# A change to a kernel

A Trainium2 kernel in Tile for eight cores. Each change is traced through the code before it is run; then its result is given, and at the end why.

## The inputs

From the reference program:

~~~python
kernel_name = 'mk_prb_d1_jaxref_r8_18aa20'
~~~

The reference program's inputs, by name, type and shape, before any split over the cores:

~~~text
L0_attn_x: bfloat16 [2, 1024, 256]
L0_attn_wq_down: bfloat16 [256, 192]
L0_attn_wq_nope: bfloat16 [192, 2048]
L0_attn_wq_rope: bfloat16 [192, 1024]
L0_attn_wkv_down: bfloat16 [256, 64]
L0_attn_wv_up: bfloat16 [64, 3072]
L0_attn_wk_nope: bfloat16 [64, 2048]
L0_attn_wk_rope: bfloat16 [64, 1024]
L0_attn_wo: bfloat16 [3072, 256]
L0_ffn_gate_w: bfloat16 [32, 256]
L0_ffn_w_gate_proj: bfloat16 [32, 96, 256]
L0_ffn_w_up_proj: bfloat16 [32, 96, 256]
L0_ffn_w_down_proj: bfloat16 [32, 256, 96]
~~~

## The kernel

This version passes the check below.

~~~python
import numpy as np
import ml_dtypes
import concourse.bass as bass
import concourse.tile as tile
from concourse import mybir
from concourse.kernels.custom_comms.mesh import tile_mesh_allgather_device, tile_mesh_alltoall_device
BF = mybir.dt.bfloat16
F32 = mybir.dt.float32
ACT = mybir.ActivationFunctionType
ALU = mybir.AluOpType
AX = mybir.AxisListType
ET = mybir.EngineType
G4 = ("core_b", "hbm")
CORES = [list(range(8))]
def input_shard_spec():
    return {
        "L0_attn_x": ("core_a", None, None),
        "L0_attn_wq_nope": (None, G4),
        "L0_attn_wq_rope": (None, G4),
        "L0_attn_wv_up": (None, G4),
        "L0_attn_wk_nope": (None, G4),
        "L0_attn_wk_rope": (None, G4),
        "L0_attn_wo": (G4, None),
        "L0_ffn_w_gate_proj": (G4, None, None),
        "L0_ffn_w_up_proj": (G4, None, None),
        "L0_ffn_w_down_proj": (G4, None, None),
    }
def _tables():
    inv = 1.0 / 10000.0 ** (np.arange(0, 64, 2, dtype=np.float32) / np.float32(64))
    fr = np.outer(np.arange(1024, dtype=np.float32), inv).astype(np.float32)
    c = np.cos(fr).T
    s = np.sin(fr).T
    cos = np.concatenate([c, c, c, c], 0)
    sin = np.concatenate([-s, s, -s, s], 0)
    return cos.astype(ml_dtypes.bfloat16), sin.astype(ml_dtypes.bfloat16)
def _consts():
    k = np.zeros((128, 288), np.float32)
    k[:, 0:128] = np.eye(128)
    k[:, 128:256] = 0.25 * np.eye(128)
    for r in range(8):
        for p in range(16):
            k[r * 16 + p, 256 + (r // 4) * 16 + p] = 1.0
    return k.astype(ml_dtypes.bfloat16)
def kernel(tc, ins, outs):
    nc = tc.nc
    out = outs[0]
    x = ins["L0_attn_x"]
    SCALE = 1.0 / 192.0**0.5
    RLO, RHI = 1e-30, 1e25
    cos_np, sin_np = _tables()
    cos_d = nc.inline_tensor(cos_np, name="ropecos")
    sin_d = nc.inline_tensor(sin_np, name="ropesin")
    k_d = nc.inline_tensor(_consts(), name="kconsts")
    with (
        tc.tile_pool(name="cst", bufs=1) as cp,
        tc.tile_pool(name="wrk", bufs=3) as wp,
        tc.tile_pool(name="pss", bufs=2, space=bass.MemoryType.PSUM) as psS,
        tc.tile_pool(name="psa", bufs=2, space=bass.MemoryType.PSUM) as psA,
        tc.tile_pool(name="psb", bufs=2, space=bass.MemoryType.PSUM) as psB,
        nc.allow_non_contiguous_dma(reason="weight layouts"),
    ):
        def big():
            return psS.tile([128, 1024], F32, name="s")
        def pa(dt=F32):
            return psA.tile([128, 512 if dt == F32 else 1024], dt, name="a")
        def pb(dt=F32):
            return psB.tile([128, 512 if dt == F32 else 1024], dt, name="b")
        xs = cp.tile([128, 8, 256], BF, name="xs")
        xv = x[0].rearrange("(j p) c -> p j c", p=128)
        nc.sync.dma_start(out=xs[:, 0:4, :], in_=xv[:, 0:4, :])
        nc.sync.dma_start(out=xs[:, 4:8, :], in_=xv[:, 4:8, :])
        kc = cp.tile([128, 288], BF, name="kc")
        nc.scalar.dma_start(out=kc[:], in_=k_d[:, :])
        ident = kc[:, 0:128]
        qident = kc[:, 128:256]
        sel = kc[:, 256:288]
        wqd = cp.tile([128, 2, 192], BF, name="wqd")
        nc.scalar.dma_start(out=wqd[:], in_=ins["L0_attn_wq_down"].rearrange("(h c) r -> c h r", c=128))
        wkn = cp.tile([64, 512], BF, name="wkn")
        nc.gpsimd.dma_start(out=wkn[:], in_=ins["L0_attn_wk_nope"][:, :])
        gw = cp.tile([32, 256], BF, name="gw")
        nc.gpsimd.dma_start(out=gw[:], in_=ins["L0_ffn_gate_w"][:, :])
        wqn = cp.tile([96, 2, 512], BF, name="wqn")
        nc.scalar.dma_start(out=wqn[:], in_=ins["L0_attn_wq_nope"].rearrange("(h r) n -> r h n", r=96))
        wg = cp.tile([128, 6, 256], BF, name="wg")
        wu = cp.tile([128, 6, 256], BF, name="wu")
        nc.sync.dma_start(out=wg[:], in_=ins["L0_ffn_w_gate_proj"].rearrange("e i c -> (e i) c").rearrange("(p k) c -> p k c", k=6))
        wqr = cp.tile([96, 2, 256], BF, name="wqr")
        nc.sync.dma_start(out=wqr[:], in_=ins["L0_attn_wq_rope"].rearrange("(h r) n -> r h n", r=96))
        wkvd = cp.tile([128, 2, 2, 64], BF, name="wkvd")
        nc.sync.dma_start(out=wkvd[:, :, 0, :], in_=ins["L0_attn_wkv_down"].rearrange("(h c) r -> c h r", c=128))
        wkr = cp.tile([64, 256], BF, name="wkr")
        nc.gpsimd.dma_start(out=wkr[:], in_=ins["L0_attn_wk_rope"][:, :])
        nc.sync.dma_start(out=wu[:], in_=ins["L0_ffn_w_up_proj"].rearrange("e i c -> (e i) c").rearrange("(p k) c -> p k c", k=6))
        cosT = cp.tile([128, 1024], BF, name="cosT")
        sinT = cp.tile([128, 1024], BF, name="sinT")
        nc.sync.dma_start(out=cosT[:], in_=cos_d[:, :])
        nc.sync.dma_start(out=sinT[:], in_=sin_d[:, :])
        wd = cp.tile([128, 2, 8, 96], BF, name="wd")
        for hh in range(2):
            nc.sync.dma_start(out=wd[:, hh, :, :], in_=ins["L0_ffn_w_down_proj"][:, hh * 128:(hh + 1) * 128, :].rearrange("e c i -> c e i"))
        wvu = cp.tile([64, 768], BF, name="wvu")
        nc.gpsimd.dma_start(out=wvu[:], in_=ins["L0_attn_wv_up"][:, :])
        wo = cp.tile([96, 8, 256], BF, name="wo")
        nc.sync.dma_start(out=wo[:], in_=ins["L0_attn_wo"].rearrange("(n d) c -> d n c", d=96))
        eps = cp.tile([128, 8], F32, name="eps")
        nc.gpsimd.memset(eps[:], 1e-5)
        mhalf = cp.tile([128, 8], F32, name="mhalf")
        nc.gpsimd.memset(mhalf[:], -0.5)
        va = cp.tile([128, 8, 65], BF, name="va")
        nc.gpsimd.memset(va[:, :, 64:65], 1.0)
        pid = nc.vector.partition_id()
        loc0 = nc.vector.snap((pid % 4) * 8)
        st = cp.tile([128, 8, 6], F32, name="st")
        mv = cp.tile([128, 8, 2], F32, name="mv")
        rstd = cp.tile([128, 8], F32, name="rstd")
        nbias = cp.tile([128, 8], F32, name="nbias")
        xn = cp.tile([128, 8, 256], BF, name="xn")
        xnT = cp.tile([128, 2, 1024], BF, name="xnT")
        wqdT = cp.tile([96, 2, 256], BF, name="wqdT")
        gwT = cp.tile([128, 2, 32], BF, name="gwT")
        wknT = cp.tile([128, 4, 64], BF, name="wknT")
        chT = cp.tile([128, 4, 256], BF, name="chT")
        bq = cp.tile([128, 2, 2, 2, 64], BF, name="bq")
        wqrP = cp.tile([128, 2, 256], BF, name="wqrP")
        wkrP = cp.tile([64, 4, 2, 32], BF, name="wkrP")
        wkrS = cp.tile([64, 2, 2, 32], BF, name="wkrS")
        wqrS = cp.tile([128, 2, 128], BF, name="wqrS")
        wgT = cp.tile([128, 6, 2, 2, 128], BF, name="wgT")
        wgTf = wgT[:].rearrange("p a b k e -> p (a b k) e")
        wdT = cp.tile([128, 6, 256], BF, name="wdT")
        wvT = cp.tile([96, 2, 4, 64], BF, name="wvT")
        wvo = cp.tile([128, 2, 256], BF, name="wvo")
        latT = cp.tile([128, 1024], BF, name="latT")
        KT = cp.tile([128, 4, 1024], BF, name="KT")
        QT = cp.tile([128, 4, 1024], BF, name="QT")
        hT = cp.tile([128, 6, 1024], BF, name="hT")
        wexp = cp.tile([128, 1024], BF, name="wexp")
        vcopy = lambda o, i: nc.vector.tensor_copy(out=o, in_=i)
        acopy = lambda o, i: nc.scalar.copy(o, i)
        with tc.manual_schedule(engines={ET.PE, ET.Activation, ET.Pool, ET.DVE}):
            def bn(j):
                nc.vector.bn_stats(out=st[:, j, :], in_=xs[:, j, :])
            def ag(j):
                nc.vector.bn_aggr(out=mv[:, j, :], in_=st[:, j, :])
            def rs_(hf):
                sl = slice(4 * hf, 4 * hf + 4)
                nc.gpsimd.tensor_tensor(out=rstd[:, sl], in0=mv[:, sl, 1], in1=eps[:, sl], op=ALU.add)
                nc.gpsimd.tensor_tensor(out=rstd[:, sl], in0=rstd[:, sl], in1=mhalf[:, sl], op=ALU.pow)
            def xtrans(hf, ev):
                pt = pa(BF)
                for ch in range(2):
                    for jj in range(4):
                        nc.tensor.transpose(pt[:, ch * 512 + jj * 128: ch * 512 + (jj + 1) * 128], xn[:, 4 * hf + jj, ch * 128:(ch + 1) * 128], ident)
                ev(xnT[:, :, hf * 512:(hf + 1) * 512], pt[:].rearrange("p (a b) -> p a b", a=2))
            blocks = [(w, ch, k) for k in range(6) for w in range(2) for ch in range(2)]
            def wtrans(n0, ev):
                pt = pb(BF)
                for n in range(8):
                    w, ch, k = blocks[n0 + n]
                    nc.tensor.transpose(pt[:, n * 128:(n + 1) * 128], (wg, wu)[w][:, k, ch * 128:(ch + 1) * 128], ident)
                ev(wgTf[:, n0:n0 + 8, :], pt[:].rearrange("p (a b) -> p a b", a=8))
            def wdtrans(k0, nk, ev):
                pt = pb(BF)
                for k in range(nk):
                    for hh in range(2):
                        nc.tensor.transpose(pt[:, k * 256 + hh * 128:k * 256 + (hh + 1) * 128], wd[:, hh, :, :].rearrange("p e (i k) -> p (e i) k", k=6)[:, :, k0 + k], ident)
                ev(wdT[:, k0:k0 + nk, :], pt[:, 0:nk * 256].rearrange("p (a b) -> p a b", a=nk))
            junk = cp.tile([128, 512], BF, name="junk")
            nc.vector.memset(junk[:], 0.0)
            pj = big()
            for i in range(9):
                nc.tensor.matmul(pj[:, 0:512], junk[:, 0:128], junk[:], start=True, stop=True)
            bn(0)
            bn(1)
            for j in range(2, 8):
                ag(j - 2)
                bn(j)
                if j == 5:
                    rs_(0)
            ag(6)
            ag(7)
            rs_(1)
            nc.gpsimd.tensor_copy(out=wkvd[:, :, 1, :], in_=wkvd[:, :, 0, :])
            for j in range(2):
                wv_ = wkr[:].rearrange("p (h f j) -> p h f j", h=4, j=2)[:, :, :, j]
                nc.gpsimd.tensor_copy(out=wkrP[:, :, j, :], in_=wv_)
                nc.gpsimd.tensor_copy(out=wkrS[:, :, 1 - j, :], in_=wv_[:, 0:2, :])
            ptw = pb(BF)
            for ch in range(2):
                for q in range(2):
                    nc.tensor.transpose(ptw[0:96, (q * 2 + ch) * 128:(q * 2 + ch + 1) * 128], wqd[:, ch, q * 96:(q + 1) * 96], ident)
            acopy(wqdT[:].rearrange("p a b -> p (a b)"), ptw[0:96, 0:512])
            ptn = pa(BF)
            for h in range(4):
                nc.tensor.transpose(ptn[:, h * 64: (h + 1) * 64], wkn[:, h * 128:(h + 1) * 128], ident[0:64, 0:64])
            for ch in range(2):
                nc.tensor.transpose(ptn[:, 256 + ch * 32: 256 + ch * 32 + 32], gw[:, ch * 128:(ch + 1) * 128], ident[0:32, 0:32])
            acopy(wknT[:].rearrange("p a b -> p (a b)"), ptn[:, 0:256])
            acopy(gwT[:].rearrange("p a b -> p (a b)"), ptn[:, 256:320])
            for hf in range(2):
                for j in range(4 * hf, 4 * hf + 4):
                    nc.vector.tensor_scalar(xn[:, j, :], xs[:, j, :], mv[:, j, 0:1], rstd[:, j:j + 1], ALU.subtract, ALU.mult)
            pc = big()
            for h in range(4):
                for q in range(2):
                    nc.tensor.matmul(pc[:, h * 256:(h + 1) * 256], wqn[:, q, h * 128:(h + 1) * 128], wqdT[:, q, :], start=q == 0, stop=q == 1)
            acopy(chT[:], pc[:].rearrange("p (a b) -> p a b", a=4))
            xtrans(0, acopy)
            xtrans(1, vcopy)
            pr = pb()
            for ch in range(2):
                for q in range(2):
                    nc.tensor.matmul(pr[:, ch * 256:(ch + 1) * 256], wqdT[:, q, ch * 128:(ch + 1) * 128], wqr[:, q, :], start=q == 0, stop=q == 1)
            for j in range(2):
                acopy(wqrP[:].rearrange("p a (h j f) -> p (a h) j f", h=4, j=2)[:, :, j, :],
                      pr[:].rearrange("p (ah f j) -> p ah f j", ah=8, j=2)[:, :, :, j])
                vcopy(wqrS[:].rearrange("p a (h j f) -> p a h j f", h=2, j=2)[:, :, :, 1 - j, :],
                      pr[:].rearrange("p (a h f j) -> p a h f j", a=2, h=4, j=2)[:, :, 0:2, :, j])
        with tc.manual_schedule(engines={ET.Pool}):
            pb_ = pa()
            for h in range(4):
                for ch in range(2):
                    o = ch * 256 + (h // 2) * 128 + (1 - h % 2) * 64
                    nc.tensor.matmul(pb_[:, o:o + 64], chT[:, h, ch * 128:(ch + 1) * 128], wknT[:, h, :], start=True, stop=True)
            def unit(u):
                J, k = 1 - u // 6, u % 6
                js = slice(J * 512, (J + 1) * 512)
                pg = pa()
                pu = pb()
                for ch in range(2):
                    nc.tensor.matmul(pg[:], wgT[:, k, 0, ch, :], xnT[:, ch, js], start=ch == 0, stop=ch == 1)
                for ch in range(2):
                    nc.tensor.matmul(pu[:], wgT[:, k, 1, ch, :], xnT[:, ch, js], start=ch == 0, stop=ch == 1)
                th = wp.tile([128, 512], F32, name="th", bufs=3)
                sg = wp.tile([128, 512], BF, name="sg", bufs=3)
                uw = wp.tile([128, 512], BF, name="uw", bufs=8)
                nc.scalar.activation(th[:], pg[:], ACT.Tanh, scale=0.5)
                nc.vector.scalar_tensor_tensor(out=sg[:], in0=th[:], scalar=1.0, in1=pg[:], op0=ALU.add, op1=ALU.mult)
                nc.vector.tensor_tensor(out=uw[:], in0=pu[:], in1=sg[:], op=ALU.mult)
                (nc.vector if u > 9 else nc.gpsimd).tensor_tensor(out=hT[:, k, js], in0=uw[:], in1=wexp[:, js], op=ALU.mult)
            pk = big()
            pl = pa()
            for J in range(2):
                for ch in range(2):
                    nc.tensor.matmul(pk[:, J * 512:(J + 1) * 512], wkvd[:, ch, :, :].rearrange("p a b -> p (a b)"), xnT[:, ch, J * 512:(J + 1) * 512], start=ch == 0, stop=ch == 1)
            for j in range(8):
                for ch in range(2):
                    nc.tensor.matmul(pl[:, j * 32:(j + 1) * 32], xnT[:, ch, j * 128:(j + 1) * 128], gwT[:, ch, :], start=ch == 0, stop=ch == 1)
            wtrans(0, acopy)
            lg = cp.tile([128, 8, 32], F32, name="lg")
            vcopy(lg[:].rearrange("p a b -> p (a b)"), pl[:, 0:256])
            acopy(latT[:], pk[:])
            acopy(bq[:].rearrange("p a b c d -> p (a b c d)"), pb_[:])
            ropes = {}
            def rope_start(which, pair, t2eng=None):
                pp = big()
                for J in range(2):
                    o = pp[:, J * 512:(J + 1) * 512]
                    if which == "k":
                        nc.tensor.matmul(o, wkrP[:, 2 * pair:2 * pair + 2, :, :].rearrange("p a b c -> p (a b c)"), latT[0:64, J * 512:(J + 1) * 512], start=True, stop=True)
                    else:
                        for ch in range(2):
                            nc.tensor.matmul(o, wqrP[:, ch, pair * 128:(pair + 1) * 128], xnT[:, ch, J * 512:(J + 1) * 512], start=ch == 0, stop=ch == 1)
                raw = wp.tile([128, 1024], BF, name="raw")
                acopy(raw[:], pp[:])
                sw = wp.tile([128, 1024], BF, name="sw")
                for a in range(4 if pair else 0):
                    b = a ^ 1
                    nc.sync.dma_start(out=sw[b * 32:(b + 1) * 32, :], in_=raw[a * 32:(a + 1) * 32, :])
                t2 = wp.tile([128, 1024], BF, name="t2")
                ropes[which, pair] = (raw, sw, t2)
            def rope_sw(which):
                pp = big()
                for J in range(2):
                    o = pp[:, J * 512:(J + 1) * 512]
                    if which == "k":
                        nc.tensor.matmul(o, wkrS[:].rearrange("p a b c -> p (a b c)"), latT[0:64, J * 512:(J + 1) * 512], start=True, stop=True)
                    else:
                        for ch in range(2):
                            nc.tensor.matmul(o, wqrS[:, ch, :], xnT[:, ch, J * 512:(J + 1) * 512], start=ch == 0, stop=ch == 1)
                raw, sw, t2 = ropes[which, 0]
                ropes[which, 0] = (raw, pp, t2)
            def rope_t2(which, pair, eng):
                raw, sw, t2 = ropes[which, pair]
                eng.tensor_tensor(out=t2[:], in0=sw[:], in1=sinT[:], op=ALU.mult)
            def rope_mul(which, pair):
                raw, sw, t2 = ropes[which, pair]
                t1 = wp.tile([128, 1024], BF, name="t1")
                nc.vector.tensor_tensor(out=t1[:], in0=raw[:], in1=cosT[:], op=ALU.mult)
                ropes[which, pair] = (t1, sw, t2)
            def rope_end(which, pair):
                dst = KT if which == "k" else QT
                t1, sw, t2 = ropes[which, pair]
                for q in range(2):
                    s = slice(q * 64, (q + 1) * 64)
                    nc.vector.tensor_tensor(out=dst[s, 2 * pair + q, :], in0=t1[s, :], in1=t2[s, :], op=ALU.add)
            def qabs(pair):
                pp = big()
                for J in range(2):
                    for ch in range(2):
                        nc.tensor.matmul(pp[:, J * 512:(J + 1) * 512], bq[:, ch, pair, :, :].rearrange("p a b -> p (a b)"), xnT[:, ch, J * 512:(J + 1) * 512], start=ch == 0, stop=ch == 1)
                acopy(QT[64:128, 2 * pair, :], pp[64:128, :])
                acopy(QT[0:64, 2 * pair + 1, :], pp[0:64, :])
            def latcopy(h, eng):
                lo = 64 if h % 2 == 0 else 0
                eng.tensor_copy(out=KT[lo:lo + 64, h, :], in_=latT[lo:lo + 64, :])
            top = cp.tile([128, 8, 8], F32, name="top")
            for j in range(8):
                nc.vector.max(out=top[:, j, :], in_=lg[:, j, :])
            lgl = cp.tile([128, 8, 8], F32, name="lgl")
            vcopy(lgl[:], lg[:, :, bass.ds(loc0, 8)])
            dt_ = cp.tile([128, 8, 16], F32, name="dt_")
            mx = top[:, :, 0:1].broadcast_to([128, 8, 8])
            nc.vector.tensor_tensor(out=dt_[:, :, 0:8], in0=top[:], in1=mx, op=ALU.subtract)
            nc.vector.tensor_tensor(out=dt_[:, :, 8:16], in0=lgl[:], in1=mx, op=ALU.subtract)
            ex = cp.tile([128, 8, 16], F32, name="ex")
            nc.scalar.activation(ex[:], dt_[:], ACT.Exp)
            rope_start("q", 0)
            rope_sw("q")
            msk = cp.tile([128, 8, 8], F32, name="msk")
            nc.vector.tensor_tensor(out=msk[:], in0=lgl[:], in1=top[:, :, 7:8].broadcast_to([128, 8, 8]), op=ALU.is_ge)
            latcopy(0, nc.vector)
            sm = cp.tile([128, 8], F32, name="sm")
            nc.vector.tensor_reduce(out=sm[:], in_=ex[:, :, 0:8], axis=AX.X, op=ALU.add)
            nc.vector.tensor_tensor(out=msk[:], in0=msk[:], in1=ex[:, :, 8:16], op=ALU.mult)
            nc.vector.reciprocal(out=sm[:], in_=sm[:])
            latcopy(1, nc.gpsimd)
            latcopy(2, nc.gpsimd)
            latcopy(3, nc.gpsimd)
            nc.vector.scalar_tensor_tensor(out=msk[:], in0=msk[:], scalar=0.5, in1=sm[:].unsqueeze(2).broadcast_to([128, 8, 8]), op0=ALU.mult, op1=ALU.mult)
            wrep = cp.tile([128, 64, 16], BF, name="wrep")
            vcopy(wrep[:], msk[:].rearrange("p a b -> p (a b)").unsqueeze(2).broadcast_to([128, 64, 16]))
            wtrans(8, acopy)
            rope_t2("q", 0, nc.vector)
            rope_mul("q", 0)
            rope_start("k", 0)
            pt = pa(BF)
            for j in range(8):
                nc.tensor.transpose(pt[:, j * 128:(j + 1) * 128], wrep[:, j * 8:(j + 1) * 8, :].rearrange("p a b -> p (a b)"), ident)
            acopy(wexp[:], pt[:])
            rope_sw("k")
            rope_t2("k", 0, nc.vector)
            wtrans(16, acopy)
            rope_mul("k", 0)
            qabs(0)
            rope_end("k", 0)
            pv = pa()
            for i in range(8):
                for ch in range(2):
                    nc.tensor.matmul(pv[:, i * 64:(i + 1) * 64], xnT[:, ch, i * 128:(i + 1) * 128], wkvd[:, ch, 0, :], start=ch == 0, stop=ch == 1)
            acopy(va[:, :, 0:64], pv[:].rearrange("p (a b) -> p a b", a=8))
            groups = {
                "B": [[(0, 0), (1, 256), (2, 512), (3, 768)]],
                "J": [[(0, 0), (1, 512)], [(2, 0), (3, 512)], [(4, 0), (5, 512), (7, 896)], [(6, 0)]],
            }
            T0 = {"A": 0, "B": 256, "J": 512}
            TN = {"A": 2, "B": 2, "J": 4}
            loc = {}
            pcs = {}
            ctxn = {}
            cT = {}
            po = {}
            part = {}
            rsall = cp.tile([128, 32], F32, name="rsall")
            rscol = {"J": 0, "B": 16, "A": 24}
            def mask(P, off):
                nc.gpsimd.affine_select(out=P[:, off:off + 128], in_=P[:, off:off + 128], pattern=[[1, 128]], compare_op=ALU.is_ge, fill=0.0, base=0, channel_multiplier=-1)
            def smm(ps, blk, h, i, off):
                t0 = max(T0[blk], 128 * i)
                w = T0[blk] + 128 * TN[blk] - t0
                nc.tensor.matmul(ps[:, off:off + w], KT[:, h, i * 128:(i + 1) * 128], QT[:, h, t0:t0 + w], start=True, stop=True)
                return t0, off + w
            def scores(blk, h, g):
                ps = big()
                P = wp.tile([128, 1024], BF, name="P", bufs=12)
                tot = 0
                for i, off in groups[blk][g]:
                    t0, e = smm(ps, blk, h, i, off)
                    loc[blk, h, i] = (P, off, t0)
                    tot = max(tot, e)
                nc.scalar.activation(P[:, 0:tot], ps[:, 0:tot], ACT.Exp, scale=SCALE)
                for i, off in groups[blk][g]:
                    if 128 * i >= T0[blk]:
                        mask(P, off)
            def scoresA(pair):
                ps = big()
                P = wp.tile([128, 1024], BF, name="P", bufs=12)
                for q in range(2):
                    for i, off in ((0, q * 512), (1, q * 512 + 256)):
                        t0, e = smm(ps, "A", 2 * pair + q, i, off)
                        loc["A", 2 * pair + q, i] = (P, off, t0)
                nc.scalar.activation(P[:].rearrange("p (q s) -> p q s", q=2)[:, :, 0:384], ps[:].rearrange("p (q s) -> p q s", q=2)[:, :, 0:384], ACT.Exp, scale=SCALE)
                for q in range(2):
                    mask(P, q * 512)
                    mask(P, q * 512 + 256)
            def pvmm(blk, h, jjs):
                if (blk, h) not in pcs:
                    pcs[blk, h] = pa()
                pc = pcs[blk, h]
                for jj in jjs:
                    j = T0[blk] // 128 + jj
                    for i in range(j + 1):
                        P, off, t0 = loc[blk, h, i]
                        o = off + 128 * j - t0
                        nc.tensor.matmul(pc[:, jj * 65:jj * 65 + 65], P[:, o:o + 128], va[:, i, :], start=i == 0, stop=i == j)
            def norm(blk, h):
                n = TN[blk]
                if blk not in ctxn:
                    ctxn[blk] = cp.tile([128, n, 256], BF, name="ctxn" + blk)
                    cT[blk] = cp.tile([128, 2, n * 128], BF, name="cT" + blk)
                pcv = pcs[blk, h][:, 0:n * 65].rearrange("p (a b) -> p a b", a=n)
                c0 = rscol[blk] + h * n
                rs = rsall[:, c0:c0 + n]
                nc.vector.reciprocal(out=rs, in_=pcv[:, :, 64])
                nc.vector.tensor_tensor(out=ctxn[blk][:, :, h * 64:(h + 1) * 64], in0=pcv[:, :, 0:64], in1=rs.unsqueeze(2).broadcast_to([128, n, 64]), op=ALU.mult)
            def ctxT(blk, pair):
                n = TN[blk]
                pt = pa(BF)
                for jj in range(n):
                    nc.tensor.transpose(pt[:, jj * 128:(jj + 1) * 128], ctxn[blk][:, jj, pair * 128:(pair + 1) * 128], ident)
                vcopy(cT[blk][:, pair, :], pt[:, 0:n * 128])
            def tailA():
                pc = big()
                pcv = pc[:].rearrange("p (h j b) -> p h j b", h=4, j=2)
                rs = rsall[:, 24:32].rearrange("p (h j) -> p h j", h=4)
                ctxn["A"] = cp.tile([128, 2, 256], BF, name="ctxnA")
                cT["A"] = cp.tile([128, 2, 256], BF, name="cTA")
                cv = ctxn["A"][:].rearrange("p j (h c) -> p h j c", h=4)
                for hp in range(2):
                    for h in (2 * hp, 2 * hp + 1):
                        for j in range(2):
                            for i in range(j + 1):
                                P, off, t0 = loc["A", h, i]
                                o = off + 128 * j - t0
                                nc.tensor.matmul(pcv[:, h, j, 0:65], P[:, o:o + 128], va[:, i, :], start=i == 0, stop=i == j)
                    sl = slice(2 * hp, 2 * hp + 2)
                    nc.vector.reciprocal(out=rs[:, sl, :], in_=pcv[:, sl, :, 64])
                    nc.vector.tensor_tensor(out=cv[:, sl, :, :], in0=pcv[:, sl, :, 0:64], in1=rs[:, sl, :].unsqueeze(3).broadcast_to([128, 2, 2, 64]), op=ALU.mult)
                okr = cp.tile([128, 32], F32, name="okr")
                okn = cp.tile([128, 1], F32, name="okn")
                part["A"] = cp.tile([128, 516], BF, name="partA")
                nc.vector.tensor_scalar(okr[:], rsall[:], RLO, None, ALU.is_ge)
                nc.vector.scalar_tensor_tensor(out=okr[:], in0=rsall[:], scalar=RHI, in1=okr[:], op0=ALU.is_le, op1=ALU.mult)
                nc.vector.tensor_reduce(out=okn[:], in_=okr[:], axis=AX.X, op=ALU.add)
                nc.vector.tensor_scalar(part["A"][:, 512:516], okn[:].broadcast_to([128, 4]), -1.0, 32.0, ALU.mult, ALU.add)
                pt = pa(BF)
                for hp in range(2):
                    for jj in range(2):
                        nc.tensor.transpose(pt[:, hp * 256 + jj * 128:hp * 256 + (jj + 1) * 128], ctxn["A"][:, jj, hp * 128:(hp + 1) * 128], ident)
                    vcopy(cT["A"][:, hp, :], pt[:, hp * 256:(hp + 1) * 256])
            def down(blk, jp):
                po[blk, jp] = pb()
                t0 = T0[blk] // 128 + 2 * jp
                nc.tensor.matmul(po[blk, jp][:], qident, xs[:, t0:t0 + 2, :].rearrange("p a b -> p (a b)"), start=True, stop=False)
                for q in range(2):
                    for k in range(6):
                        nc.tensor.matmul(po[blk, jp][:, q * 256:(q + 1) * 256], hT[:, k, (t0 + q) * 128:(t0 + q + 1) * 128], wdT[:, k, :], start=False, stop=False)
            def proj(blk, pair):
                for jj in range(TN[blk]):
                    nc.tensor.matmul(po[blk, jj // 2][:, (jj % 2) * 256:(jj % 2 + 1) * 256], cT[blk][:, pair, jj * 128:(jj + 1) * 128], wvo[:, pair, :], start=False, stop=pair == 1 and jj % 2 == 1)
            def evac(blk):
                n = TN[blk]
                if blk not in part:
                    part[blk] = cp.tile([128, n * 256], BF, name="part" + blk)
                if n == 4:
                    acopy(part[blk][:, 0:512], po[blk, 0][:])
                    vcopy(part[blk][:, 512:1024], po[blk, 1][:])
                else:
                    acopy(part[blk][:, 0:256], po[blk, 0][:, 0:256])
                    vcopy(part[blk][:, 256:512], po[blk, 0][:, 256:512])
            got = {}
            red = {}
            every = {}
            XW = {"J": 1024, "B": 512, "A": 516}
            def send(blk):
                if blk not in got:
                    got[blk] = cp.tile([128, XW[blk]], BF, name="got" + blk)
                tile_mesh_alltoall_device(tc, got[blk][:], part[blk][:], "R (S p) f -> S (R p) f", replica_groups=CORES, stream=blk)
            def reduce(blk):
                n = TN[blk]
                xw = XW[blk]
                if blk not in red:
                    red[blk] = cp.tile([32, xw], BF, name="red" + blk)
                    every[blk] = cp.tile([128, 2, xw], BF, name="every" + blk)
                hw = n * 128
                for q in range(2):
                    e = xw if q else hw
                    ps = pa()
                    nc.tensor.matmul(ps[0:32, 0:e - q * hw], sel, got[blk][:, q * hw:e], start=True, stop=True)
                    (vcopy if q else acopy)(red[blk][:, q * hw:e], ps[0:32, 0:e - q * hw])
                tile_mesh_allgather_device(tc, every[blk][:], red[blk][:], "R (b p) f -> S (R p) b f", {"b": 2}, replica_groups=CORES, stream=blk)
                for b in range(2):
                    (nc.scalar if b and blk == "A" else nc.sync).dma_start(out=out[b, T0[blk]:T0[blk] + 128 * n, :].rearrange("(j p) c -> p j c", p=128), in_=every[blk][:, b, 0:n * 256].rearrange("p (j c) -> p j c", j=n))
            def exact_attention():
                Qf = QT[:].rearrange("p h t -> p (h t)")
                Kf = KT[:].rearrange("p h t -> p (h t)")
                with tc.For_i(0, 4, 1) as h:
                    for j in range(8):
                        blk = "A" if j < 2 else "B" if j < 4 else "J"
                        jj = j - T0[blk] // 128
                        w = 128 * (j + 1)
                        ps = big()
                        for s0 in range(0, w, 512):
                            e = min(w, s0 + 512)
                            nc.tensor.matmul(ps[:, s0:e], Qf[:, bass.ds(h * 1024 + j * 128, 128)], Kf[:, bass.ds(h * 1024 + s0, e - s0)], start=True, stop=True)
                        sc = wp.tile([128, 1024], F32, name="sc", bufs=2)
                        vcopy(sc[:, 0:w], ps[:, 0:w])
                        nc.gpsimd.affine_select(out=sc[:, j * 128:w], in_=sc[:, j * 128:w], pattern=[[-1, 128]], compare_op=ALU.is_ge, fill=-3.4e38, base=0, channel_multiplier=1)
                        mx_ = wp.tile([128, 1], F32, name="mx_")
                        nc.vector.tensor_reduce(out=mx_[:], in_=sc[:, 0:w], axis=AX.X, op=ALU.max)
                        nc.vector.tensor_scalar(sc[:, 0:w], sc[:, 0:w], mx_[:], None, ALU.subtract)
                        P = wp.tile([128, 1024], BF, name="P", bufs=12)
                        nc.scalar.activation(P[:, 0:w], sc[:, 0:w], ACT.Exp, scale=SCALE)
                        pt = pa(BF)
                        for i in range(j + 1):
                            nc.tensor.transpose(pt[:, i * 128:(i + 1) * 128], P[:, i * 128:(i + 1) * 128], ident)
                        PT = wp.tile([128, 1024], BF, name="P", bufs=12)
                        vcopy(PT[:, 0:w], pt[:, 0:w])
                        pc = pa()
                        for i in range(j + 1):
                            nc.tensor.matmul(pc[:, 0:65], PT[:, i * 128:(i + 1) * 128], va[:, i, :], start=i == 0, stop=i == j)
                        ri = wp.tile([128, 1], F32, name="ri")
                        nc.vector.reciprocal(out=ri[:], in_=pc[:, 64:65])
                        nc.vector.tensor_scalar(ctxn[blk][:, jj, bass.ds(h * 64, 64)], pc[:, 0:64], ri[:], None, ALU.mult)
                for blk in ("J", "B", "A"):
                    ctxT(blk, 0)
                    ctxT(blk, 1)
                    for jp in range(TN[blk] // 2):
                        down(blk, jp)
                    proj(blk, 0)
                    proj(blk, 1)
                    evac(blk)
                    send(blk)
                    reduce(blk)
            def wvprep1():
                pt = pb(BF)
                for h in range(4):
                    for q in range(2):
                        nc.tensor.transpose(pt[0:96, (q * 4 + h) * 64:(q * 4 + h + 1) * 64], wvu[:, h * 192 + q * 96:h * 192 + (q + 1) * 96], ident[0:64, 0:64])
                vcopy(wvT[:].rearrange("p q h l -> p (q h l)"), pt[0:96, 0:512])
            def wvprep2():
                pw = pa()
                for h in range(4):
                    for q in range(2):
                        nc.tensor.matmul(pw[(h % 2) * 64:(h % 2) * 64 + 64, (h // 2) * 256:(h // 2 + 1) * 256], wvT[:, q, h, :], wo[:, 2 * h + q, :], start=q == 0, stop=q == 1)
                acopy(wvo[:].rearrange("p a b -> p (a b)"), pw[:])
            rope_end("q", 0)
            wvprep1()
            wdtrans(0, 4, acopy)
            fill = {
                (0, 1): [lambda: rope_start("q", 1), lambda: rope_t2("q", 1, nc.gpsimd)],
                (0, 2): [lambda: rope_mul("q", 1)],
                (0, 3): [lambda: rope_start("k", 1), lambda: rope_t2("k", 1, nc.gpsimd)],
                (1, 0): [lambda: rope_mul("k", 1), lambda: wdtrans(4, 2, acopy)],
                (1, 1): [lambda: qabs(1)],
                (1, 2): [lambda: rope_end("q", 1)],
                (1, 3): [lambda: rope_end("k", 1)],
                (2, 1): [wvprep2],
            }
            fu = {(0, 0): 0, (0, 1): 1, (0, 2): 2, (0, 3): 3, (1, 0): 4, (1, 2): 5, (1, 3): 6, (2, 0): 7, (2, 2): 8, (2, 3): 9, (3, 0): 10, (3, 2): 11}
            for h in range(4):
                for g in range(4):
                    scores("J", h, g)
                    if h > 0 and g == 1:
                        pvmm("J", h - 1, [0, 1])
                    if h > 0 and g == 2:
                        pvmm("J", h - 1, [2, 3])
                        norm("J", h - 1)
                    for f in fill.get((h, g), []):
                        f()
                    if (h, g) in fu:
                        unit(fu[h, g])
                if h == 2:
                    ctxT("J", 0)
            scores("B", 0, 0)
            pvmm("J", 3, [0, 1])
            scores("B", 1, 0)
            pvmm("J", 3, [2, 3])
            norm("J", 3)
            down("J", 0)
            scores("B", 2, 0)
            down("J", 1)
            ctxT("J", 1)
            proj("J", 0)
            scores("B", 3, 0)
            proj("J", 1)
            evac("J")
            send("J")
            for h in range(4):
                if h % 2 == 0:
                    scoresA(h // 2)
                pvmm("B", h, [0, 1])
                norm("B", h)
            ctxT("B", 0)
            ctxT("B", 1)
            reduce("J")
            tailA()
            down("B", 0)
            proj("B", 0)
            proj("B", 1)
            evac("B")
            send("B")
            down("A", 0)
            proj("A", 0)
            proj("A", 1)
            evac("A")
            send("A")
            reduce("B")
            reduce("A")
        ones = cp.tile([128, 1], BF, name="ones")
        nc.gpsimd.memset(ones[:], 1.0)
        pf = pb()
        nc.tensor.matmul(pf[0:1, 0:2], ones[:], every["A"][:, :, 512], start=True, stop=True)
        bad = cp.tile([1, 1], mybir.dt.int32, name="bad")
        badf = cp.tile([1, 1], F32, name="badf")
        nc.vector.tensor_reduce(out=badf[:], in_=pf[0:1, 0:2], axis=AX.X, op=ALU.add)
        vcopy(bad[:], badf[:])
        nbad = nc.values_load(bad[:], skip_runtime_bounds_check_because="only compared with zero, never used as an address")
        with tc.If(nbad > 0):
            exact_attention()
~~~

## The check

Each version is built for the chip and then run in the instruction-level simulator with its race detector on. The run must end, and the outputs must be finite and agree with the reference within bounds. A version can fail by a data race, a semaphore race, a deadlock, NaN or inf, wrong values, a read of memory that it has not written, or a refusal by the build. The simulator fills memory that was never written with NaN and refuses most reads of bytes that still belong to an earlier tile. Tile gives a tile its slot at its first write; tiles of one tag take their slots in the order in which the code first writes them, while other ready work may be reordered; a deadlock over slots is found when the kernel is built.

## Change 1, to the kernel above

~~~diff
--- before.py
+++ after.py
@@ -217,7 +217,7 @@
                       pr[:].rearrange("p (ah f j) -> p ah f j", ah=8, j=2)[:, :, :, j])
                 vcopy(wqrS[:].rearrange("p a (h j f) -> p a h j f", h=2, j=2)[:, :, :, 1 - j, :],
                       pr[:].rearrange("p (a h f j) -> p a h f j", a=2, h=4, j=2)[:, :, 0:2, :, j])
-        with tc.manual_schedule(engines={ET.Pool}):
+        with tc.manual_schedule(engines={ET.SP}):
             pb_ = pa()
             for h in range(4):
                 for ch in range(2):
@@ -456,9 +456,11 @@
                 for q in range(2):
                     for k in range(6):
                         nc.tensor.matmul(po[blk, jp][:, q * 256:(q + 1) * 256], hT[:, k, (t0 + q) * 128:(t0 + q + 1) * 128], wdT[:, k, :], start=False, stop=False)
-            def proj(blk, pair):
-                for jj in range(TN[blk]):
-                    nc.tensor.matmul(po[blk, jj // 2][:, (jj % 2) * 256:(jj % 2 + 1) * 256], cT[blk][:, pair, jj * 128:(jj + 1) * 128], wvo[:, pair, :], start=False, stop=pair == 1 and jj % 2 == 1)
+            def proj(blk, jp):
+                for pair in range(2):
+                    for q in range(2):
+                        jj = 2 * jp + q
+                        nc.tensor.matmul(po[blk, jp][:, q * 256:(q + 1) * 256], cT[blk][:, pair, jj * 128:(jj + 1) * 128], wvo[:, pair, :], start=False, stop=pair == 1 and q == 1)
             def evac(blk):
                 n = TN[blk]
                 if blk not in part:
@@ -528,8 +530,7 @@
                     ctxT(blk, 1)
                     for jp in range(TN[blk] // 2):
                         down(blk, jp)
-                    proj(blk, 0)
-                    proj(blk, 1)
+                        proj(blk, jp)
                     evac(blk)
                     send(blk)
                     reduce(blk)
@@ -573,37 +574,35 @@
                         unit(fu[h, g])
                 if h == 2:
                     ctxT("J", 0)
-            scores("B", 0, 0)
+            scoresA(0)
             pvmm("J", 3, [0, 1])
-            scores("B", 1, 0)
+            scoresA(1)
             pvmm("J", 3, [2, 3])
             norm("J", 3)
+            scores("B", 0, 0)
+            scores("B", 1, 0)
+            tailA()
+            scores("B", 2, 0)
+            ctxT("J", 1)
+            scores("B", 3, 0)
+            for h in range(4):
+                pvmm("B", h, [0, 1])
+                norm("B", h)
             down("J", 0)
-            scores("B", 2, 0)
+            proj("J", 0)
             down("J", 1)
-            ctxT("J", 1)
-            proj("J", 0)
-            scores("B", 3, 0)
             proj("J", 1)
             evac("J")
             send("J")
-            for h in range(4):
-                if h % 2 == 0:
-                    scoresA(h // 2)
-                pvmm("B", h, [0, 1])
-                norm("B", h)
             ctxT("B", 0)
             ctxT("B", 1)
-            reduce("J")
-            tailA()
             down("B", 0)
             proj("B", 0)
-            proj("B", 1)
             evac("B")
             send("B")
+            reduce("J")
             down("A", 0)
             proj("A", 0)
-            proj("A", 1)
             evac("A")
             send("A")
             reduce("B")
~~~

### Trace

1. The diff, hunk by hunk.
 - `manual_schedule(engines={ET.Pool})` becomes `{ET.SP}`: the fixed engine order moves from the Pool stream to the sync stream.
 - `proj(blk, pair)` becomes `proj(blk, jp)`: tag "b", banks `po[blk, jp]`, operands `cT`, `wvo`.
 - `exact_attention`: `proj(blk, jp)` moves inside the `jp` loop.
 - The main tail: `scoresA(0)`, `scoresA(1)` and `tailA()` go ahead of the B context work. The J down/proj/evac/send follow the B norms, and `reduce("J")` moves after `send("B")`. Touched: tags "s", "a", "b", "P", and the tiles `rsall`, `okr`, `part["A"]`, `ctxn`, `cT`.

2. Engine set. Can the sync stream in code order lock up? Its visible entries after the first section are the `sw` copies in `rope_start` (pair 1) and the output `dma_start` lines in `reduce`. The `sw` copies wait on `raw`, written by ACT from a matmul that needs nothing later from SP. The outputs come in the order J, B, A. J's output waits for `every["J"]`, which needs every core's `send("J")`, and that stands before `reduce("J")` in all cores' code. What the mesh helpers issue, and on which engines, is not printed; no conclusion is drawn from them.

3. Pool leaves the manual set. Does any visible Pool operation rely on program order alone? `mask(P, off)` modifies `P` after the Exp and before `pvmm` reads it; `latcopy(1..3)` fills `KT`; the product into `hT` reads `uw` and `wexp`. These are dependencies through tiles, which receive semaphores whichever order is chosen. The Trainium skill warns that consecutive Pool instructions are no barrier between its cores. Here each reader of Pool output works on the same partitions or on another engine that takes a wait.

4. New `proj`. For J, jp=0: pair 0 gives jj 0,1 into columns 0:256 and 256:512; pair 1 repeats with `stop` at q=1. For jp=1: jj is 2,3 into `po["J",1]`. For B and A only jp=0, with jj 0,1. The calls supply exactly J 0 and 1, B 0, A 0. The set of products matches the old one, eight for J and four each for B and A.

5. Accumulation bits. Each `down` opens its bank with `qident` at `start=True` over all 512 columns, then everything uses `start=False`. No other group opens in that bank before `evac`. By the Trainium skill, matmuls without the first flag add where the bit is set, and TensorE writes land in issue order, so the regrouping keeps the sum. `cT["J"]` pair 0 comes from `ctxT("J", 0)` at h=2, after `norm("J", 1)` at (2,2); pair 1 comes from `ctxT("J", 1)`, after `norm("J", 3)`.

6. PSUM slots. Tag "b", two slots: `po["J",0]`, `po["J",1]`, then `po["B",0]` takes a slot freed by `evac("J")`, then A. Tag "a": J head 3's `pc`, `tailA`'s `pt`, `ctxT("J",1)`'s `pt`, four B `pc`, two B `pt`, then the reduce tiles. Each is consumed before the second following allocation must write. Tag "s": A0, A1, B0, B1, tailA's `pc`, B2, B3; every one is drained by ACT or DVE. No slot cycle appears.

7. Tag "P", 12 slots. Live at the tightest point: four for J head 3, two for A, four for B, so 10. A's two are read by `tailA`. None needs a thirteenth.

8. `tailA`'s inputs. `loc["A", h, i]` is filled for heads 0..3 by `scoresA(0)` and `scoresA(1)`, both before the call. `va` is ready. It writes `rsall[:, 24:32]` in two passes of four columns through `rs[:, sl, :]`.

9. The same function then runs `tensor_scalar(okr[:], rsall[:], RLO, None, ALU.is_ge)` over all 32 columns. Who has written them by now? `rscol = {"J": 0, "B": 16, "A": 24}` and `c0 = rscol[blk] + h * n`. J heads 0..3 wrote 0:4, 4:8, 8:12, 12:16, the last through `norm("J", 3)`. A wrote 24:32. B writes 16:18, 18:20, 20:22, 22:24 from `norm("B", h)`.

10. In the old tail the loop with `norm("B", h)` stood before `tailA()`. Now `tailA()` stands after `scores("B", 1, 0)`, and the B loop follows `scores("B", 3, 0)`. Could dependency tracking put the B writes first? No: a write later in the code than a read of the same bytes is a write-after-read, held after that read. Columns 16:24 of `rsall` therefore have no writer. `rsall` is a single tile in the `bufs=1` pool under its own tag, with no memset. No earlier fill exists.

11. Consequence. Those eight columns hold the NaN fill. The `is_ge` and the following `is_le` both read them. If the comparisons yielded 0 and the run were let through, `okn` would be 24, and `okn * -1 + 32` would be 8 in `part["A"][:, 512:516]`. Then `nbad > 0` would send every core into `exact_attention`, which might still produce finite, correct outputs. So the outputs alone need not expose the fault; the unwritten read itself does.

12. `exact_attention`. Inside the `jp` loop, `down(blk, jp)` then `proj(blk, jp)` uses `cT` from both `ctxT` calls above it. That is consistent.

13. Remaining tail. `evac("A")` writes 0:512 of `part["A"]`, and 512:516 comes from `tailA`, both before `send("A")`. `reduce("J")` after `send("B")` touches separate `got`/`red` tiles.

14. Weighing. The regrouped sums, slots and sync order close on visible lines. The mesh helpers' part is unseen. The certain fault on every schedule is the read of `rsall[:, 16:24]` in `tailA` before any `norm("B", h)`. It is expected to surface as a read of never-written memory. The next possibility is the NaN being reported as such, and a smaller one is a silent passage through the fallback. Forecast: G.

Verdict before the run: it reads memory that it has not written, or goes out of bounds (chance of passing: 12 in 100).

### Result

The version read memory that it had not written, or went out of bounds.

~~~text
concourse.bass_interp.WorkerFailure: Worker process crashed during simulation: 1 (exit code 1), 2 (exit code 1), 3 (exit code 1), 4 (exit code 1), 5 (exit code 1), 6 (exit code 1), 7 (exit code 1), 8 (exit code 1)
Worker 1 raised RuntimeError: Attempt to read data for sbuf tensor rsall_440 (id: 63) accessed memory that's partially uninitialized
(The other workers' errors are in this exception's `raised`, and on stderr.)
~~~

## Trying a fix

Steps 9 to 11 found this fault. The partly uninitialized tensor in Worker 1's message, rsall_440 (id 63), is `rsall`, whose columns 16:24 lack a writer. A repair can leave A early and place only the range check after every `norm("B", h)`, before `send("A")`.

~~~diff
--- before.py
+++ after.py
@@ -438,4 +438,10 @@
                     nc.vector.reciprocal(out=rs[:, sl, :], in_=pcv[:, sl, :, 64])
                     nc.vector.tensor_tensor(out=cv[:, sl, :, :], in0=pcv[:, sl, :, 0:64], in1=rs[:, sl, :].unsqueeze(3).broadcast_to([128, 2, 2, 64]), op=ALU.mult)
+                pt = pa(BF)
+                for hp in range(2):
+                    for jj in range(2):
+                        nc.tensor.transpose(pt[:, hp * 256 + jj * 128:hp * 256 + (jj + 1) * 128], ctxn["A"][:, jj, hp * 128:(hp + 1) * 128], ident)
+                    vcopy(cT["A"][:, hp, :], pt[:, hp * 256:(hp + 1) * 256])
+            def okcheck():
                 okr = cp.tile([128, 32], F32, name="okr")
                 okn = cp.tile([128, 1], F32, name="okn")
@@ -445,9 +451,4 @@
                 nc.vector.tensor_reduce(out=okn[:], in_=okr[:], axis=AX.X, op=ALU.add)
                 nc.vector.tensor_scalar(part["A"][:, 512:516], okn[:].broadcast_to([128, 4]), -1.0, 32.0, ALU.mult, ALU.add)
-                pt = pa(BF)
-                for hp in range(2):
-                    for jj in range(2):
-                        nc.tensor.transpose(pt[:, hp * 256 + jj * 128:hp * 256 + (jj + 1) * 128], ctxn["A"][:, jj, hp * 128:(hp + 1) * 128], ident)
-                    vcopy(cT["A"][:, hp, :], pt[:, hp * 256:(hp + 1) * 256])
             def down(blk, jp):
                 po[blk, jp] = pb()
@@ -602,4 +603,5 @@
             send("B")
             reduce("J")
+            okcheck()
             down("A", 0)
             proj("A", 0)
~~~

All 32 columns of `rsall` have writers when `okcheck()` reads them: J 0:16, B 16:24, A 24:32. `part["A"]` gets its four flag columns before `send("A")`, and no tile or slot is added. The remaining risk is a fault hidden so far: the mesh helpers' operations under the new SP order and the freed Pool order, which no printed line settles. The visible dependencies close, so a pass is likelier than not. Chance of passing: 77 in 100.

The patched version passed the check.

The pass confirms that the moved range check cures the fault: it reads `rsall` after the four `norm("B", h)` calls and fills `part["A"][:, 512:516]` before `send("A")`. A's early scores and context, the regrouped `proj` and the `ET.SP` order all stay; only the check stands later in the code. The check does not show that the fallback is skipped, nor was the patched version run on a chip.

## Why change 1 failed

The deciding rule, that unwritten memory may as a rule not be read, comes from the check. Before the change, the loop calling `norm("B", h)` stood ahead of `tailA()`, which protected the same whole-tile read.

On a chip (not run) the code shows eight columns of stale SBUF bytes being judged. The B sums would go unguarded, and `exact_attention` could be entered or skipped by accident, although the outputs might still be right for ordinary inputs.

The trace in hindsight. The forecast was right, and by the real cause. Steps 9 and 10 decided it: column ownership from `rscol` and `c0`, then the moved loop set against `tailA()`, including whether the scheduler could reverse them. Both hold. Two details are loose: step 2 counts every output `dma_start` in `reduce` to the sync stream, but A's second one goes out on `nc.scalar`; and step 7's 10 is only an upper bound, since in code order `pvmm("J", 3, [2, 3])` has read J head 3's four tiles before the first B tile is written. Step 11's passage through the fallback was a supposition; the run stopped at the read instead. Step 2 left the mesh helpers open, as they are not printed. Beyond the read of `rsall`, the failing run settles that the build accepted the program; the patched version's pass, which keeps the sync-stream order and the regrouped `proj`, supports steps 2 to 7 in the simulator.

To carry over. When a reordering moves a function that reads a whole shared statistics tile, list the writer of every column and confirm each stands before the call in the new order.
